# A change to a kernel

A Trainium2 kernel in raw Bass. Each change is traced through the code before it is run; then its result is given, and at the end why.

## The inputs

The reference program's inputs, by name, type and shape:

~~~text
x: float32 [3125, 256]
src: int32 [103125]
dst: int32 [103125]
edge_attr_64: float32 [103125, 64]
edge_type_6: int32 [103125]
edge_weight1: float32 [103125, 1]
node_type_3: int32 [3125]
L0_gnn_Wk: float32 [3, 256, 256]
L0_gnn_bk: float32 [3, 256]
L0_gnn_Wq: float32 [3, 256, 256]
L0_gnn_bq: float32 [3, 256]
L0_gnn_Wv: float32 [3, 256, 256]
L0_gnn_bv: float32 [3, 256]
L0_gnn_Wa: float32 [3, 256, 256]
L0_gnn_ba: float32 [3, 256]
L0_gnn_rel_pri: float32 [6, 4]
L0_gnn_rel_att: float32 [6, 4, 64, 64]
L0_gnn_rel_msg: float32 [6, 4, 64, 64]
L0_gnn_skip: float32 [3]
L0_gnn_ln_g: float32 [3, 256]
L0_gnn_ln_b: float32 [3, 256]
L1_gnn_W_node: float32 [256, 128]
L1_gnn_b_node: float32 [128]
L1_gnn_W_edge: float32 [256, 128]
L1_gnn_b_edge: float32 [128]
L1_gnn_W_mlp: float32 [128, 256]
L1_gnn_b_mlp: float32 [256]
L2_gnn_W1: float32 [320, 256]
L2_gnn_b1: float32 [256]
L2_gnn_W2: float32 [256, 256]
L2_gnn_b2: float32 [256]
L2_gnn_Wg: float32 [320, 256]
L2_gnn_bg: float32 [256]
L2_gnn_gamma: float32 [256]
L2_gnn_beta: float32 [256]
L3_gnn_W1: float32 [256, 256]
L3_gnn_a_src1: float32 [8, 32]
L3_gnn_a_dst1: float32 [8, 32]
L3_gnn_b1: float32 [256]
L3_gnn_W2: float32 [256, 256]
L3_gnn_a_src2: float32 [8, 32]
L3_gnn_a_dst2: float32 [8, 32]
L3_gnn_b2: float32 [256]
~~~

## The kernel

This version passes the check below. Parts that the changes do not touch are left out, as marked.

~~~python
from contextlib import ExitStack
import concourse.bass as bass
from concourse import mybir
F32 = mybir.dt.float32
# ... lines 5 to 10 stand in the diff
P = 128
D = 256
SLOTS = 8
SUPER = P * SLOTS
# ... lines 15 to 19 left out
U = 3
# ... lines 21 to 29 left out
UT = 2
# ... lines 31 to 33 left out
START = 16
LN_EPS = 1e-5
def ds(i, n):
    return bass.ds(i, n)
# ... lines 38 to 49 left out
def gnn(nc, a, out, n_nodes, n_edges):
    NPAD = a["x"].shape[0]
    EPAD = P * a["src"].shape[1]
    NB = NPAD // P
    NS = EPAD // SUPER
    NT = NS * SLOTS
    PAIRS = NS // 2
    GROUPS = NS // U
    TURNS = GROUPS // 2
# ... lines 59 to 64 left out
    def sb(ctx, name, shape, dt=F32):
        return ctx.enter_context(nc.sbuf_tensor(name, shape, dt))
    def ps(ctx, name, shape):
        return ctx.enter_context(nc.psum_tensor(name, shape, F32))
    def dram(name, shape):
        return nc.dram_tensor(name, shape, F32, kind="Internal").ap()
    serial = [0]
    class Stage:
# ... lines 73 to 93 left out
        def sb(self, name, shape, dt=F32):
            return sb(self.ctx, self.tag + name, shape, dt)
        def ps(self, name, shape):
            return ps(self.ctx, self.tag + name, shape)
# ... lines 98 to 102 left out
    type_rows_table = dram("type_rows_table", [TYPES, NPAD])
    dst_rel_table = dram("dst_rel_table", [P, NT + (U + 2) * SLOTS])
    first_table = dram("first_table", [P, NT])
# ... lines 106 to 111 stand in the diff
    rstd = sb(top, "rstd", [P, NB])
    nmr = sb(top, "nmr", [P, NB])
    ident = sb(top, "ident", [P, P])
    iota_row = sb(top, "iota_row", [P, P])
    ones_col = sb(top, "ones_col", [P, 1])
    minus_node = sb(top, "minus_node", [P, NB])
    work = sb(top, "work", [1, NS + 2 * U + 2, 4], I32)
    type_mask = sb(top, "type_mask", [P, TYPES, NB])
    ends = sb(top, "ends", [NS, 6, 2])
    typed_idx = sb(early, "typed_idx", [P, NT + UT * SLOTS], I32)
# ... lines 122 to 124 left out
    typed_work = sb(early, "typed_work", [1, NS + 2 * U + 2, 4], I32)
# ... lines 126 to 129 left out
    X = sb(hidden, "x_in", [P, NB, D])
    def block_of(b):
        return ds(b, 1)
# ... lines 133 to 139 stand in the diff
            ids_i = st.sb("ids_i", [P, NT], I32)
            dz = st.sb("dz", [P, NT])
            db = st.sb("db", [P, NT])
# ... lines 143 to 149 left out
            least = st.sb("least", [P, 2, NS])
            red = st.sb("red", [NS, 2])
            row = st.sb("row", [1, 10, NS])
# ... lines 153 to 158 stand in the diff
            begins = st.sb("begins", [NS, SUPER])
            pens = st.sb("pens", [NS, 3, SUPER], BF16)
            use = st.sb("use", [NS, 2, 2])
            minus_p = st.sb("minus_p", [P, 1])
            ends_cols = st.sb("ends_cols", [NS, 2, 2, P])
            nt_i = st.sb("nt_i", [P, NB], I32)
            nt3_i = st.sb("nt3_i", [TYPES, NPAD], I32)
            nt_f = st.sb("nt_f", [P, NB])
            nt3_f = st.sb("nt3_f", [TYPES, NPAD])
            col_i = st.sb("col_i", [P, 1], I32)
            iota_col = st.sb("iota_col", [P, 1])
            ones_row = st.sb("ones_row", [1, P])
            node_i = st.sb("node_i", [P, NB], I32)
            row128_i = st.sb("row128_i", [P, P], I32)
# ... lines 173 to 179 left out
            with nc.Block() as block:
                @block.sync
                def _(sp):
                    by_super = a["dst_row"][0:EPAD].rearrange("(s e) -> s e", e=SUPER)
                    sp.dma_start(dst_i[:, :], a["dst"]).then_inc(S["loads"], 16)
                    sp.dma_start(src_i[:, :], a["src"]).then_inc(S["loads"], 16)
                    sp.dma_start(type_i[:, :], a["etype"]).then_inc(S["loads"], 16)
                    sp.dma_start(dsc_i[:, 1:SUPER + 1], by_super).then_inc(S["loads"], 16)
                    sp.dma_start(X[:, :, :], a["x"].rearrange("(b p) d -> p b d", p=P)).then_inc(S["loads"], 16)
                    with nc.allow_non_contiguous_dma(reason="one node type per partition"):
                        sp.dma_start(nt_i[:, :], a["ntype"].rearrange("(b p) -> p b", p=P)).then_inc(S["loads"], 16)
                    sp.dma_start(nt3_i[:, :], a["ntype"].partition_broadcast(TYPES)).then_inc(S["loads"], 16)
                    sp.dma_start(row_i[:, 0, 0:1], a["dst_row"][0:1].unsqueeze(0)).then_inc(S["loads"], 16)
                    sp.dma_start(row_i[:, 1, 0:1], a["dst_row"][0:1].unsqueeze(0)).then_inc(S["loads"], 16)
                    sp.wait_ge(S["consts"], START + 1)
                    with nc.allow_non_contiguous_dma(reason="one edge per supertile"):
                      sp.dma_start(dsc_i[1:NS, 0:1], by_super[0:NS - 1, SUPER - 1:SUPER]).then_inc(S["edge_cols"], 16)
                      sp.dma_start(dsc_i[0:NS - 1, SUPER + 1:SUPER + 2], by_super[1:NS, 0:1]).then_inc(S["edge_cols"], 16)
                    sp.wait_ge(S["consts"], START + 9)
# ... lines 199 to 204 stand in the diff
                    sp.dma_start(pen_table[0:NS, :, :], pens[:, :, :]).then_inc(S["stored"], 16)
                    sp.dma_start(pen_table[NS:NS + 2 * U, :, :], pens[0:2 * U, :, :]).then_inc(S["stored"], 16)
                    sp.wait_ge(S["types_ready"], START + 1)
# ... lines 208 to 214 stand in the diff
                    nc.gpsimd.memset(dsc_i[:, 0:1], 0)
                    nc.gpsimd.memset(dsc_i[:, SUPER + 1:SUPER + 2], 0).then_inc(S["consts"], 1)
# ... lines 217 to 223 left out
                    nc.gpsimd.iota(ids_i[:, :].rearrange("p (s j) -> p s j", j=SLOTS), pattern=[[SUPER, NS], [P, SLOTS]],
                                   base=0, channel_multiplier=1).then_inc(S["consts"], 1)
                    nc.gpsimd.iota(sid_i[:, :], pattern=[[1, SUPER + 2]], base=-1,
                                   channel_multiplier=SUPER).then_inc(S["consts"], 1)
                    nc.gpsimd.memset(NODE[:, :, 0:SUM_W], 0.0).then_inc(S["consts"], 1)
                @block.vector
                def _(dve):
                    v = nc.vector
                    link = Link(dve, S["link_dve"])
                    dve.wait_ge(S["loads"], 16 * LOADS)
                    dve.wait_ge(S["edge_cols"], 32)
# ... lines 235 to 242 left out
                    v.tensor_scalar(minus_node[:, :], node_i[:, :], -1.0, None, ALU.mult)
# ... lines 244 to 257 left out
                    v.tensor_copy(typed_idx[:, 0:NT], tmp[:, :])
                    dve.wait_ge(S["t_ready"], START + 1)
# ... lines 260 to 265 stand in the diff
                    link(v.tensor_tensor(dsc[:, :], dsc[:, :], sid[:, :], ALU.add))
                    link(v.tensor_tensor(dsc[:, 0:SUPER], dsc[:, 0:SUPER], flag[:, :], ALU.add))
                    link(v.tensor_tensor(flag[:, :], dsc[:, 1:SUPER + 1], dsc[:, 0:SUPER], ALU.not_equal))
                    link(v.tensor_copy(begins[:, :], flag[:, :]))
                    v.memset(begins[:, 0:1], 1.0).then_inc(S["first_ready"], 1)
                    half = SUPER // 2
                    before, head = dsc[:, 0:half + 1:half], dsc[:, 1:half + 2:half]
                    tail, after = dsc[:, half:SUPER + 1:half], dsc[:, half + 1:SUPER + 2:half]
# ... lines 274 to 321 left out
                    v.tensor_tensor(by_tile(dst_rel[:, SLOTS:SLOTS + NT]), by_tile(db[:, :]), over_slots(psC[:, 0:NS]),
                                    ALU.subtract).then_inc(S["rel_ready"], 1)
# ... lines 324 to 354 left out
                    v.tensor_copy(by_tile(first[:, :]), psD[:, :].rearrange("p (j s) -> p s j", j=SLOTS)[:, 0:NS, :]
                                  ).then_inc(S["begins_ready"], 1)
# ... lines 357 to 416 left out
    def typed_tables():
        with Stage(("masks", "hm", "hT_ps", "hT", "qkv", "kv", "kvT_ps", "kvT", "rel", "rel_a", "rel_v",
# ... lines 419 to 444 left out
            with nc.Block() as block:
                @block.gpsimd
                def _(pool):
                    nc.gpsimd.memset(b_in[:, :], 0.0)
                    nc.gpsimd.memset(type_rows[:, :], 0.0).then_inc(S["zeroed"], 1)
                @block.sync
                def _(sp):
                    for t in range(TYPES):
                        sp.dma_start(mask_rows[:, t, :], type_rows_table[t, :].partition_broadcast(P)).then_inc(S["types_in"], 16)
# ... lines 454 to 458 left out
                    sp.wait_ge(S["zeroed"], START + 1)
# ... lines 460 to 463 left out
                    for h in range(H0):
# ... lines 465 to 468 left out
                        with nc.allow_non_contiguous_dma(reason="six priorities of a head"):
                            sp.dma_start(pri[half, h // 2, :],
                                         a["rel_pri"][:, h].partition_broadcast(64)).then_inc(S["rel_in"], 16)
                    with sp.Fori(0, NB) as b:
# ... lines 473 to 476 left out
                        sp.dma_start(q_table[ds(b * P, P), :], NODE[:, block_of(b), 0:D].squeeze(1)).then_inc(S["k_out"], 16)
                        sp.wait_ge(S["k_out"], 32 * b + 32)
                        sp.sem_inc(S["stored"], 1)
                    sp.wait_ge(S["k_out"], 32 * NB)
                @block.scalar
                def _(act):
# ... lines 483 to 487 left out
                    def finish_block(b, ahead):
# ... lines 489 to 494 left out
                        act.wait_ge(S["stored"], START + b)
# ... lines 496 to 506 left out
                def _(dve):
# ... lines 508 to 534 left out
                    def finish_block(b, ahead):
                        dve.wait_ge(S["qkv"], START + b + 1)
                        v.tensor_copy(kv[:, :], psY[:, D:3 * D]).then_inc(S["kv"], 1)
                        v.tensor_copy(NODE[:, block_of(b), 0:D].squeeze(1), psY[:, 0:D]).then_inc(S["kv"], 1)
                        if ahead:
                            mask_turned(b + 1)
                        dve.wait_ge(S["stored"], START + b)
# ... lines 542 to 607 left out
    def slot_rows_in(eng, slot, i):
        eng.wait_ge(slot_landed[slot], 16 * SLOTS * (i + 1 + TURNS * group_passes[0]))
# ... lines 610 to 635 left out
    def block_number(b):
        return nc.s_assert_within(b, 0, NB - 1, skip_runtime_bounds_check_because=BOUNDED)
# ... lines 638 to 666 left out
    def typed_pass():
        HALF = SLOTS // 2
        G = H0 * RELS
        HS = SUPER // 2
        WT = 2 * UT * H0
        BACK = WT + T_LANES
        with Stage(("idx_staged", "hotrow", "expanded", "x_hotrow", "x_expanded", "expand_read", "rows_read", "scored",
                    "to_scan_ps", "deltas", "exped", "totalled", "back_ps", "messages", "onehot", "x_onehot", "summed",
                    "x_summed", "opened", "x_opened", "ready", "zeroed", "link_dve", "link_act"),
                   ("dst0", "dst1", "q0", "q1", "xq", "pens_in", "acc0", "acc1", "x_acc", "open0", "open1", "ends_out")) as st:
# ... lines 677 to 683 stand in the diff
            xhot = st.sb("xhot", [P, SLOTS, P])
            q_rows = st.sb("q_rows", [P, UT, D])
# ... lines 686 to 733 left out
            with nc.Block() as block:
                @block.gpsimd
                def _(pool):
# ... lines 737 to 757 left out
                            hold(pool, held)
                            stage(q + 1, (g + 1) % PER_TURN)
# ... lines 760 to 766 stand in the diff
                    def query_rows(s, u):
                        _, _, low, _ = work_typed(sp, s + 1)
# ... lines 769 to 777 left out
                    def penalties(q):
                        for half in range(2):
                            for u in range(UT):
                                at = (half * UT + u) * G
                                sp.dma_start(pens[at:at + G, :, :],
                                             pen_table[ds(UT * q + u, 1), :, half * HS:(half + 1) * HS].squeeze(0).partition_broadcast(G)
                                             ).then_inc(S["pens_in"], 16)
                    def store(q, u):
# ... lines 786 to 794 left out
                        sp.dma_start(open_table[ds(s, 1), :, :].squeeze(0), outs[NQ:P, u, :]).then_inc(S[f"open{u}"], 16)
# ... lines 796 to 843 left out
                    for u in range(UT):
                        sp.wait_ge(S[f"open{u}"], 16 * T_GROUPS + 16)
                        sp.wait_ge(S[f"acc{u}"], 16 * T_GROUPS + 16)
                        sp.wait_ge(S[f"dst{u}"], 16 * (T_GROUPS + 2))
# ... lines 848 to 853 left out
                def _(dve):
# ... lines 855 to 951 left out
                    v.memset(zeros[:, :], 0.0).then_inc(S["zeroed"], 1)
# ... lines 953 to 968 left out
                def _(act):
                    link = Link(act, S["link_act"])
                    def rows_one_hot(out, u, low):
                        flat = out.rearrange("n j p -> n (j p)")
                        link(nc.scalar.activation(flat, dst_row[:, u, :], ACT.Square, bias=low))
                        return nc.scalar.activation(flat, flat, ACT.Relu, bias=ones_col[:, :], scale=-1.0)
                    def make_hotrow(q, u, landed):
                        s = UT * q + u
                        link.turn()
                        act.wait_ge(S[f"dst{u}"], landed)
                        act.wait_ge(S["expanded"], START + 2 * s - 2)
                        hold(act, held)
                        rows_one_hot(hotrow[:, u, :, :], u, minus_lo[:, ds(s, 1)]).then_inc(S["hotrow"], 1)
                    def make_hot(q, u):
# ... lines 983 to 985 left out
                        for j in range(SLOTS):
                            last = nc.scalar.activation(hot[:, u, j, :], iota_row[:, :], ACT.Square,
                                                        bias=minus_rel[:, ds(s * SLOTS + j, 1)])
# ... lines 989 to 991 left out
                    def make_extra_hotrows(q, u):
                        s = UT * q + u
                        more = more_of(act, s + 1)
                        link.turn()
                        with act.If(more):
                            x0, x1 = extras_typed(act, s + 1)
                            with act.Fori(x0, x1) as x:
                                link.turn()
                                act.wait_ge(S["x_expanded"], START + x)
                                hold(act, held)
                                link(nc.scalar.activation(x_low[:, :], minus_lo[:, ds(s, 1)], ACT.Identity, bias=x_shift[:, ds(window_number(x + 1 - x0), 1)]))
                                rows_one_hot(xhotrow[:, :, :], u, x_low[:, :]).then_inc(S["x_hotrow"], 1)
                                act.wait_ge(S["x_hotrow"], START + x + 1)
                                hold(act, held)
                        link.turn()
                        nc.scalar.copy(mark[:, u:u + 1], ones_col[:, :]).then_inc(S["rows_read"], 1)
# ... lines 1008 to 1052 left out
                def _(pe):
                    def expand(q, u):
                        s = UT * q + u
                        more = more_of(pe, s + 1)
                        def bring(onehots, queries, h, fresh):
                            for j in range(HALF):
                                last = nc.tensor.matmul(psE[h][:, j * D:(j + 1) * D], onehots[0:NQ, h * HALF + j, :],
                                                        queries, start=(fresh and j % 2 == 0), stop=True, skip_group_check=True)
                            return last
                        pe.wait_ge(S["hotrow"], START + s + 1)
                        pe.wait_ge(S[f"q{u}"], 16 * q + 16)
                        with pe.If(more):
                            for h in range(2):
                                pe.wait_ge(S["expand_read"], START + 2 * s + h - 1)
                                bring(hotrow[:, u, :, :], q_rows[0:NQ, u, :], h, True)
                            x0, x1 = extras_typed(pe, s + 1)
                            with pe.Fori(x0, x1) as x:
                                pe.wait_ge(S["x_hotrow"], START + x + 1)
                                pe.wait_ge(S["xq"], 16 * x + 16)
                                for h in range(2):
                                    last = bring(xhotrow, xq_rows[0:NQ, :], h, False)
                                last.then_inc(S["x_expanded"], 1)
                            for h in range(2):
                                nc.tensor.matmul(psE[h][:, 0:2], hotrow[0:NQ, u, h * HALF, :], zeros[0:NQ, :], start=False, stop=True,
                                                 skip_group_check=True).then_inc(S["expanded"], 1)
                        with pe.Else():
                            for h in range(2):
                                pe.wait_ge(S["expand_read"], START + 2 * s + h - 1)
                                bring(hotrow[:, u, :, :], q_rows[0:NQ, u, :], h, True).then_inc(S["expanded"], 1)
# ... lines 1082 to 1129 left out
                    pe.wait_ge(S["zeroed"], START + 1)
# ... lines 1131 to 1140 left out
    def typed_combine():
        G = H0 * RELS
        with Stage(("flags", "flag_rows", "coefs", "coef_cols", "comb", "hot", "summed", "added", "link_dve", "link_act",
# ... lines 1144 to 1160 left out
            with nc.Block() as block:
                @block.sync
                def _(sp):
                    sp.dma_start(NODE[:, :, 0:SUM_W], acc_table[0:NPAD, :].rearrange("(b p) d -> p b d", p=P)).then_inc(S["node_in"], 16)
                    with nc.allow_non_contiguous_dma(reason="first and last edge of a supertile"):
                        for half in range(2):
                            for u in range(UT):
                                at = (half * UT + u) * G
                                for n, tile in enumerate((end_max, end_sum)):
                                    sp.dma_start(tile[:, :, half, :].rearrange("g (q u) k -> g u q k", u=UT)[:, u, :, :],
                                                 ends_table[n, at:at + G, :, :]).then_inc(S["loads"], 16)
# ... lines 1172 to 1188 left out
                def _(dve):
                    v = nc.vector
                    link = Link(dve, S["link_dve"])
                    flat = "g s h n -> g (s h n)"
# ... lines 1193 to 1273 left out
    def weighted_pass(table):
        with Stage(("idx_staged", "onehot", "x_onehot", "summed", "x_summed", "x_added", "added", "link_dve")) as st:
# ... lines 1276 to 1283 left out
            with nc.Block() as block:
# ... lines 1285 to 1288 left out
                def _(dve):
# ... lines 1290 to 1299 left out
                    with dve.Fori(0, TURNS) as i:
                        for n in range(2 * U):
                            s = 2 * U * i + n
                            x0, x1, b0, more = work_of(dve, s + 1)
# ... lines 1304 to 1343 left out
    def edge_mlp_pass():
        with Stage(("onehot", "x_onehot", "pre_ps", "pre", "gate", "rT_ps", "rT", "core", "msg", "summed", "added", "x_summed",
# ... lines 1346 to 1374 left out
            with nc.Block() as block:
# ... lines 1376 to 1427 left out
                def _(dve):
# ... lines 1429 to 1438 left out
                    with dve.Fori(0, PAIRS) as i:
                        for u in range(2):
                            s = 2 * i + u
                            x0, x1, b0, more = work_of(dve, s)
# ... lines 1443 to 1577 left out
    def finish_typed():
        with Stage(("prep", "sk", "tm", "tT_ps", "tT", "trans", "h", "mixed", "var", "std", "norm_ready", "normed",
# ... lines 1580 to 1605 left out
            with nc.Block() as block:
# ... lines 1607 to 1617 left out
                def _(act):
# ... lines 1619 to 1628 left out
                    for b in range(NB):
# ... lines 1630 to 1634 left out
                        normed(act, h[:, block_of(b), :].squeeze(1), b).then_inc(S["h"], 1)
# ... lines 1636 to 1638 left out
                    for b in range(NB):
                        nc.scalar.activation(NODE[:, block_of(b), 0:D].squeeze(1), NODE[:, block_of(b), 0:D].squeeze(1),
                                             ACT.Identity, bias=shift[:, ds(b, 1)], scale=rs[:, ds(b, 1)]).then_inc(S["normed"], 1)
# ... lines 1642 to 1721 left out
    def store_normed():
        with Stage(("h",), ("h_out",)) as st:
            S = st.sem
            h = st.sb("h", [P, NB, D])
            with nc.Block() as block:
                @block.scalar
                def _(act):
                    with act.Fori(0, NB) as b:
                        normed(act, h[:, block_of(b), :].squeeze(1), b).then_inc(S["h"], 1)
                @block.sync
                def _(sp):
                    with sp.Fori(0, NB) as b:
                        sp.wait_ge(S["h"], START + b + 1)
                        sp.dma_start(h_table[ds(b * P, P), :], h[:, block_of(b), :].squeeze(1)).then_inc(S["h_out"], 16)
                    sp.wait_ge(S["h_out"], 16 * NB)
    def finish_weighted():
        with Stage(("h", "hT_ps", "hT", "hid_ps", "hid", "y", "update", "added"), ("w_in",)) as st:
# ... lines 1739 to 1750 left out
            with nc.Block() as block:
                @block.sync
                def _(sp):
# ... lines 1754 to 1756 left out
                    sp.dma_start(bm[:, :], a["l1_bm"].partition_broadcast(P)).then_inc(S["w_in"], 16)
# ... lines 1758 to 1778 left out
                        v.tensor_tensor(upd[:, b % 3, :], psY[b % 2][:, 0:D], bm[:, :], ALU.add).then_inc(S["update"], 1)
# ... lines 1780 to 1821 left out
    def edge_mlp_table():
        with Stage(("h", "hT_ps", "hT", "y", "rows"), ("w_in", "r_out")) as st:
            S = st.sem
            w = st.sb("w", [P, 2, 2 * D])
            bias = st.sb("bias", [P, 2 * D])
# ... lines 1827 to 1831 left out
            with nc.Block() as block:
                @block.sync
                def _(sp):
                    for n, (wn, bn) in enumerate((("l2_w1", "l2_b1"), ("l2_wg", "l2_bg"))):
                        sp.dma_start(w[:, :, n * D:(n + 1) * D], a[wn][0:D, :].rearrange("(c p) d -> p c d", p=P)).then_inc(S["w_in"], 16)
                        sp.dma_start(bias[:, n * D:(n + 1) * D], a[bn].partition_broadcast(P)).then_inc(S["w_in"], 16)
                    with sp.Fori(0, NB) as b:
                        sp.wait_ge(S["rows"], START + b + 1)
                        sp.dma_start(p_table[ds(b * P, P), :], r[:, block_of(b), :].squeeze(1)).then_inc(S["r_out"], 16)
# ... lines 1841 to 1878 left out
    def finish_edge_mlp():
        with Stage(("h", "var", "std", "norm_ready", "normed", "link_dve"), ("w_in",)) as st:
# ... lines 1881 to 1891 left out
            with nc.Block() as block:
                @block.sync
                def _(sp):
                    sp.dma_start(g[:, :], a["l2_gamma"].partition_broadcast(P)).then_inc(S["w_in"], 16)
                    sp.dma_start(be[:, :], a["l2_beta"].partition_broadcast(P)).then_inc(S["w_in"], 16)
                @block.scalar
                def _(act):
                    with act.Fori(0, NB) as b:
                        normed(act, h[:, block_of(b), :].squeeze(1), b).then_inc(S["h"], 1)
# ... lines 1901 to 1903 left out
                    with act.Fori(0, NB) as b:
                        nc.scalar.activation(h[:, block_of(b), :].squeeze(1), NODE[:, block_of(b), 0:D].squeeze(1),
                                             ACT.Identity, bias=shift[:, ds(b, 1)], scale=rs[:, ds(b, 1)]).then_inc(S["normed"], 1)
# ... lines 1907 to 1925 left out
    def gat_tables(layer, dst_alpha, dst_split, elu_source):
        with Stage(("h", "low", "low_exp", "elu", "hT_ps", "hT", "y", "rows", "weighed", "alphas", "link_dve"), ("w_in", "r_out")) as st:
# ... lines 1928 to 1938 left out
            with nc.Block() as block:
                @block.sync
                def _(sp):
                    sp.dma_start(w[:, :, :], a[f"l3_w{layer}"].rearrange("(c p) d -> p c d", p=P)).then_inc(S["w_in"], 16)
                    for n, name in enumerate(("src", "dst")):
                        sp.dma_start(asd[:, n, :], a[f"l3_a_{name}{layer}"].rearrange("h c -> (h c)").partition_broadcast(P)).then_inc(S["w_in"], 16)
                    with sp.Fori(0, NB) as b:
                        sp.wait_ge(S["alphas"], START + b + 1)
                        sp.dma_start(g_table[layer - 1][ds(b * P, P), :], r[:, block_of(b), :].squeeze(1)).then_inc(S["r_out"], 16)
                    sp.wait_ge(S["r_out"], 16 * NB)
                @block.scalar
                def _(act):
# ... lines 1951 to 1954 left out
                    def take_block(b):
                        act.wait_ge(S["hT_ps"], START + max(b - 1, 0))
                        if elu_source:
                            nc.scalar.copy(h[:, b % 2, :].rearrange("p (h c) -> p h c", h=H3),
                                           sums[:, block_of(b), :, :].squeeze(1)).then_inc(S["h"], 1)
                        else:
                            normed(act, h[:, b % 2, :], b).then_inc(S["h"], 1)
                    def copy_rows(b):
                        act.wait_ge(S["y"], START + b + 1)
                        nc.scalar.copy(r[:, block_of(b), 0:D].squeeze(1), psY[b % 2][:, 0:D]).then_inc(S["rows"], 1)
# ... lines 1965 to 2025 left out
                        last.then_inc(S["y"], 1)
    def gat_pass(layer, dst_split):
# ... lines 2028 to 2039 stand in the diff
            xhot = st.sb("xhot", [P, SLOTS, P])
            msg = st.sb("msg", [P, U, SLOTS, MSG_W])
            pens = st.sb("pens", [LANES, 2, 2, SUPER], BF16)
            seg = st.sb("seg", [LANES, SUPER])
# ... lines 2044 to 2056 left out
            psX = st.ps("psX", [P, SUPER])
# ... lines 2058 to 2067 left out
            with nc.Block() as block:
                @block.gpsimd
                def _(pool):
# ... lines 2071 to 2104 stand in the diff
                def _(dve):
                    v = nc.vector
                    link = Link(dve, S["link_dve"])
# ... lines 2108 to 2119 left out
                    def raise_max(sums, b, count):
                        best_b = best[:, ds(b, 1), :].squeeze(1)
# ... lines 2122 to 2125 left out
                    def add_scaled(sums, b, count):
                        at = NODE[:, ds(b, 1), :].squeeze(1).rearrange("p (h c) -> p h c", h=H3)
# ... lines 2128 to 2133 left out
                    def combine(s, n, ahead, ahead_u, block):
                        b0, more = block
# ... lines 2136 to 2196 left out
                    def group(i, g, ahead, blocks):
# ... lines 2198 to 2203 left out
                        if ahead:
                            segment_maxima(i + g, 1 - g)
                        combine(s + 1, (g + 1) % 2, s + U + 1, 1, blocks[1])
                        if ahead:
                            differences(i + g, 1 - g)
                        combine(s + 2, g % 2, s + U + 2, 2, blocks[2])
                        if ahead:
# ... lines 2211 to 2214 left out
                    v.memset(zeros[:, :].bitcast(F32), 0.0).then_inc(S["zeroed"], 1)
# ... lines 2216 to 2222 left out
                    with dve.Fori(0, TURNS - 1) as i:
                        for g in range(2):
                            group(i, g, True, blocks_of(dve, 6 * i + U * g + 1, U))
                    group(TURNS - 1, 0, True, blocks_of(dve, 6 * TURNS - 5, U))
                    group(TURNS - 1, 1, False, blocks_of(dve, 6 * TURNS - 2, U))
# ... lines 2228 to 2246 stand in the diff
                                x0, x1 = extras_of(act, U * q + u + 1)
                                with act.Fori(x0, x1) as x:
# ... lines 2249 to 2255 stand in the diff
                        link.turn()
                        act.wait_ge(delta, turn)
                        nc.scalar.activation(low[:, 0, :], dm[:, :], ACT.Relu)
# ... lines 2259 to 2279 left out
                        act.wait_ge(S["onehot"], START + 6 * i + U * g + U)
                        nc.scalar.activation(group_view(psU), diff[:, g, :, :, :], ACT.Exp).then_inc(S["weights"], 1)
# ... lines 2282 to 2311 stand in the diff
                    for g in range(2):
                        group(TURNS - 1, g, False, g == 1)
                @block.tensor
                def _(pe):
# ... lines 2316 to 2322 left out
                    def expand(q, u):
                        s = U * q + u
                        (b0, _), = blocks_of(pe, s + 1)
                        pe.wait_ge(S["hotrow"], START + s + 1)
                        if u == 0:
                            pe.wait_ge(S["scored"], START + q)
                        bring(u, hotrow[:, u, :, :], block_number(b0), u == 0).then_inc(S["expanded"], 1)
                    def expand_extras(q):
                        blocks = blocks_of(pe, U * q + 1, U)
                        for u in range(U):
                            b0, more = blocks[u]
                            with pe.If(more):
                                x0, x1 = extras_of(pe, U * q + u + 1)
                                with pe.Fori(x0, x1) as x:
                                    pe.wait_ge(S["x_hotrow"], START + x + 1)
                                    bring(u, xhotrow, block_number(b0 + 1 + x - x0), False).then_inc(S["x_expanded"], 1)
                        nc.tensor.matmul(psE[:, 0:2], none[:, :], zeros[:, :], start=False, stop=True,
                                         skip_group_check=True).then_inc(S["ready"], 1)
# ... lines 2341 to 2369 left out
                                                       ident[0:LANES, 0:LANES])
                        last.then_inc(S["back_ps"], 1)
# ... lines 2372 to 2379 stand in the diff
                            turn_scores(q + 1)
                        scatter_extra(s, 0)
                        if next_rows:
                            expand(q + 2, 0)
                        scatter(s + 2, 2, g % 2)
                        if next_scores:
                            turn_back(q + 1)
# ... lines 2387 to 2396 stand in the diff
                    turn_scores(0)
# ... lines 2398 to 2403 stand in the diff
                    group(TURNS - 1, 0, True, False)
                    group(TURNS - 1, 1, False, False)
    def gat_normalise(layer, last_layer):
        with Stage(("link_dve", "done"), ("w_in", "stored")) as st:
# ... lines 2408 to 2412 left out
            bias = bb[:, :].rearrange("p (h c) -> p h c", h=H3).unsqueeze(1).to_broadcast([P, NB, H3, HW3 - 1])
            with nc.Block() as block:
                @block.sync
                def _(sp):
                    sp.dma_start(bb[:, :], a[f"l3_b{layer}"].partition_broadcast(P)).then_inc(S["w_in"], 16)
                    if last_layer:
                        full = n_nodes // P
                        sp.wait_ge(S["done"], START + 1)
                        sp.dma_start(out[0:full * P, :].rearrange("(b p) d -> p b d", p=P), X[:, 0:full, :]).then_inc(S["stored"], 16)
                        if n_nodes > full * P:
                            sp.dma_start(out[full * P:n_nodes, :], X[0:n_nodes - full * P, full, :]).then_inc(S["stored"], 16)
                        sp.wait_ge(S["stored"], 16 + 16 * (n_nodes > full * P))
                @block.vector
                def _(dve):
                    v = nc.vector
                    link = Link(dve, S["link_dve"])
# ... lines 2429 to 2512 left out
~~~

## The check

Each version is built for the chip and then run in the instruction-level simulator with its race detector on. The run must end, and the outputs must be finite and agree with the reference within bounds. A version can fail by a data race, a semaphore race, a deadlock, NaN or inf, wrong values, a read of memory that it has not written, or a refusal by the build. The simulator fills memory that was never written with NaN and refuses most reads of bytes that still belong to an earlier tile.

## Change 1, to the kernel above

~~~diff
--- before.py
+++ after.py
@@ -5,6 +5,7 @@
 F32R = mybir.dt.float32r
 BF16 = mybir.dt.bfloat16
 I32 = mybir.dt.int32
+U16 = mybir.dt.uint16
 ALU = mybir.AluOpType
 ACT = mybir.ActivationFunctionType
 AX = mybir.AxisListType
@@ -106,6 +107,8 @@
     h_table = dram("h_table", [NPAD, D])
     p_table = dram("p_table", [NPAD, 2 * D])
     g_table = [dram(f"g_table{n}", [NPAD, D + H3]) for n in range(2)]
+    ROWS = a["dst_row"].shape[0] // SUPER
+    dst_table = nc.dram_tensor("dst_table", [ROWS, SUPER], U16, kind="Internal").ap()
     pen_table = nc.dram_tensor("pen_table", [NS + 2 * U, 3, SUPER], BF16, kind="Internal").ap()
     NODE = sb(top, "node_values", [P, NB, ACC_W])
     mean_var = sb(top, "mean_var", [P, NB, 2])
@@ -133,7 +136,7 @@
     def prepare():
         with Stage(("consts", "stats_ready", "t_ready", "red_ready", "row_ready", "lo_ready",
                     "lo_wide", "first_ready", "first_cols", "pens_ready", "ends_ready", "ends_wide", "types_ready",
-                    "rel_ready", "begins_ready", "link_dve", "link_pool"), ("loads", "edge_cols", "stored")) as st:
+                    "rel_ready", "begins_ready", "short_ready", "link_dve", "link_pool"), ("loads", "edge_cols", "stored")) as st:
             dst_i = st.sb("dst_i", [P, NT], I32)
             type_i = st.sb("type_i", [P, NT], I32)
             src_i = st.sb("src_i", [P, NT], I32)
@@ -153,6 +156,7 @@
             row_i = st.sb("row_i", [1, 2, NS], I32)
             dsc_i = st.sb("dsc_i", [NS, SUPER + 2], I32)
             dsc = st.sb("dsc", [NS, SUPER + 2])
+            dst_short = st.sb("dst_short", [NS, SUPER], U16)
             sid_i = st.sb("sid_i", [NS, SUPER + 2], I32)
             sid = st.sb("sid", [NS, SUPER + 2])
             flag = st.sb("flag", [NS, SUPER])
@@ -199,6 +203,9 @@
                     sp.dma_start(acc_table[0:NPAD, :].rearrange("(b p) d -> p b d", p=P), NODE[:, :, 0:SUM_W]).then_inc(S["stored"], 16)
                     sp.dma_start(acc_table[NPAD:NPAD + P, :], NODE[:, 0, 0:SUM_W]).then_inc(S["stored"], 16)
                     sp.dma_start(q_table[NPAD:NPAD + P, :], NODE[:, 0, 0:D]).then_inc(S["stored"], 16)
+                    sp.wait_ge(S["short_ready"], START + 1)
+                    sp.dma_start(dst_table[0:NS, :], dst_short[:, :]).then_inc(S["stored"], 16)
+                    sp.dma_start(dst_table[NS:ROWS, :], dst_short[0:ROWS - NS, :]).then_inc(S["stored"], 16)
                     sp.wait_ge(S["rel_ready"], START + 1)
                     sp.dma_start(dst_rel_table[:, :], dst_rel[:, :]).then_inc(S["stored"], 16)
                     sp.wait_ge(S["pens_ready"], START + 1)
@@ -208,7 +215,7 @@
                     sp.dma_start(type_rows_table[:, :], nt3_f[:, :]).then_inc(S["stored"], 16)
                     sp.wait_ge(S["begins_ready"], START + 1)
                     sp.dma_start(first_table[:, :], first[:, :]).then_inc(S["stored"], 16)
-                    sp.wait_ge(S["stored"], 16 * 8)
+                    sp.wait_ge(S["stored"], 16 * 10)
                 @block.gpsimd
                 def _(pool):
                     link = Link(pool, S["link_pool"])
@@ -260,6 +267,7 @@
                     v.tensor_reduce(red[:, 0:1], psA[0:NS, 0:P], AX.X, ALU.min)
                     v.tensor_reduce(red[:, 1:2], psA[0:NS, P:2 * P], AX.X, ALU.max).then_inc(S["red_ready"], 1)
                     link(v.tensor_copy(sid[:, :], sid_i[:, :]))
+                    v.tensor_copy(dst_short[:, :], dsc_i[:, 1:SUPER + 1]).then_inc(S["short_ready"], 1)
                     v.tensor_copy(dsc[:, :], dsc_i[:, :])
                     link(v.tensor_scalar(flag[:, :], sid[:, 0:SUPER], 0.0, FAR, ALU.is_lt, ALU.mult))
                     link(v.tensor_scalar(sid[:, :], sid[:, :], float(n_edges), FAR, ALU.is_ge, ALU.mult))
@@ -677,7 +685,7 @@
             S = st.sem
             rows = st.sb("rows", [P, T_SLOTS, SLOTS, KV_W])
             stage_idx = st.sb("stage_idx", [P, T_SLOTS // UT, UT * SLOTS], I32)
-            dst_row = st.sb("dst_row", [P, UT, SUPER], I32)
+            dst_row = st.sb("dst_row", [P, UT, SUPER], U16)
             hotrow = st.sb("hotrow", [P, UT, SLOTS, P])
             xhotrow = st.sb("xhotrow", [P, SLOTS, P])
             hot = st.sb("hot", [P, UT, SLOTS, P])
@@ -760,7 +768,7 @@
                     group(T_GROUPS, 0)
                 @block.sync
                 def _(sp):
-                    by_super = a["dst_row"].rearrange("(s e) -> s e", e=SUPER)
+                    by_super = dst_table
                     def dst_rows(s, u):
                         sp.dma_start(dst_row[:, u, :], by_super[ds(s, 1), :].squeeze(0).partition_broadcast(P)
                                      ).then_inc(S[f"dst{u}"], 16)
@@ -2028,12 +2036,12 @@
         with Stage(("idx_staged", "scored", "hotrow", "expanded", "x_hotrow", "x_expanded", "to_scan_ps",
                     "scanned", "back_ps", "diffed", "weights", "messages", "msg_cols", "onehot", "summed", "delta", "factors",
                     "combined", "rows_read", "zeroed", "ready", "x_onehot", "x_summed", "x_delta", "x_factors", "x_combined", "link_dve", "link_act"),
-                   ("dst0", "dst1", "dst2", "pens0", "pens1")) as st:
+                   (*(f"dst{n}" for n in range(2 * U)), "pens0", "pens1")) as st:
             S = st.sem
             LANES = U * H3
             rows = st.sb("rows", [P, 2 * U, SLOTS, GAT_W])
             stage_idx = st.sb("stage_idx", [P, 2, U * SLOTS], I32)
-            dst_row = st.sb("dst_row", [P, U, SUPER], I32)
+            dst_row = st.sb("dst_row", [P, 2, U, SUPER], U16)
             hotrow = st.sb("hotrow", [P, U, SLOTS, P], F32R)
             xhotrow = st.sb("xhotrow", [P, SLOTS, P], F32R)
             hot = st.sb("hot", [P, U, SLOTS, P])
@@ -2071,34 +2079,33 @@
                     gather_groups(pool, S, g_table[layer - 1], src_idx, rows, stage_idx, S["messages"], 5, S["scored"], 1)
                 @block.sync
                 def _(sp):
-                    by_super = a["dst_row"].rearrange("(s e) -> s e", e=SUPER)
-                    def dst_rows(s, u):
-                        sp.dma_start(dst_row[:, u, :], by_super[ds(s, 1), :].squeeze(0).partition_broadcast(P)
-                                     ).then_inc(S[f"dst{u}"], 16)
+                    by_super = dst_table
+                    def group_rows(q, g):
+                        for u in range(U):
+                            sp.dma_start(dst_row[:, g, u, :], by_super[ds(U * q + u, 1), :].squeeze(0).partition_broadcast(P)
+                                         ).then_inc(S[f"dst{U * g + u}"], 16)
                     def penalties(q, g):
                         for u in range(U):
                             sp.dma_start(pens[u * H3:(u + 1) * H3, g, :, :],
                                          pen_table[ds(U * q + u, 1), 0:2, :].squeeze(0).partition_broadcast(H3)
                                          ).then_inc(S[f"pens{g}"], 16)
-                    def group_rows(q):
-                        for u in range(U):
-                            dst_rows(U * q + u, u)
-                    group_rows(0)
                     for g in range(2):
+                        group_rows(g, g)
                         penalties(g, g)
                     sp.wait_ge(S["rows_read"], START + 1)
-                    group_rows(1)
+                    group_rows(2, 0)
                     sp.wait_ge(S["scanned"], START + 1)
                     penalties(2, 0)
                     with sp.Fori(0, TURNS - 1) as i:
                         for g in range(2):
                             q = 2 * i + g
                             sp.wait_ge(S["rows_read"], START + q + 2)
-                            group_rows(q + 2)
+                            group_rows(q + 3, 1 - g)
                             sp.wait_ge(S["scanned"], START + q + 2)
                             penalties(q + 3, 1 - g)
                     for u in range(U):
-                        sp.wait_ge(S[f"dst{u}"], 16 * GROUPS)
+                        sp.wait_ge(S[f"dst{u}"], 16 * TURNS + 16)
+                        sp.wait_ge(S[f"dst{U + u}"], 16 * TURNS)
                     sp.wait_ge(S["pens0"], 16 * U * TURNS + 16 * U)
                     sp.wait_ge(S["pens1"], 16 * U * TURNS)
                 @block.vector
@@ -2228,19 +2235,20 @@
                 @block.scalar
                 def _(act):
                     link = Link(act, S["link_act"])
-                    def rows_one_hot(out, u, b):
+                    def rows_one_hot(out, g, u, b):
                         flat = out.rearrange("n j p -> n (j p)")
-                        link(nc.scalar.activation(flat, dst_row[:, u, :], ACT.Square, bias=minus_node[:, ds(b, 1)]))
+                        link(nc.scalar.activation(flat, dst_row[:, g, u, :], ACT.Square, bias=minus_node[:, ds(b, 1)]))
                         return nc.scalar.activation(flat, flat, ACT.Relu, bias=ones_col[:, :], scale=-1.0)
-                    def make_hotrow(q, u):
-                        s = U * q + u
+                    def make_hotrow(i, g, u):
+                        s = 6 * i + U * g + u
                         (b0, _), = blocks_of(act, s + 1)
                         link.turn()
-                        act.wait_ge(S[f"dst{u}"], 16 * q + 16)
+                        act.wait_ge(S[f"dst{U * g + u}"], 16 * i + 16)
                         act.wait_ge(S["expanded"], START + s - 2)
                         hold(act, held)
-                        rows_one_hot(hotrow[:, u, :, :], u, block_number(b0)).then_inc(S["hotrow"], 1)
-                    def make_extra_hotrows(q):
+                        rows_one_hot(hotrow[:, u, :, :], g, u, block_number(b0)).then_inc(S["hotrow"], 1)
+                    def make_extra_hotrows(i, g):
+                        q = 2 * i + g
                         for u in range(U):
                             (b0, more), = blocks_of(act, U * q + u + 1)
                             with act.If(more):
@@ -2249,7 +2257,7 @@
                                     link.turn()
                                     act.wait_ge(S["x_expanded"], START + x)
                                     hold(act, held)
-                                    rows_one_hot(xhotrow[:, :, :], u, block_number(b0 + 1 + x - x0)).then_inc(S["x_hotrow"], 1)
+                                    rows_one_hot(xhotrow[:, :, :], g, u, block_number(b0 + 1 + x - x0)).then_inc(S["x_hotrow"], 1)
                             link.turn()
                         nc.scalar.copy(mark[:, :], ones_col[:, :]).then_inc(S["rows_read"], 1)
                     def factors(delta, turn, count):
@@ -2282,30 +2290,27 @@
                     def group(i, g, ahead, last=False):
                         q = 2 * i + g
                         s = 6 * i + U * g
+                        if ahead:
+                            make_hotrow(i + 1, g, 0)
+                            make_hotrow(i + 1, g, 1)
                         make_factors(s)
                         if ahead:
-                            make_hotrow(q + 2, 0)
-                        if ahead:
-                            make_hotrow(q + 2, 1)
+                            make_hotrow(i + 1, g, 2)
                         make_factors(s + 1)
                         if ahead:
-                            make_hotrow(q + 2, 2)
+                            make_extra_hotrows(i + 1, g)
                         make_factors(s + 2)
                         if not last:
                             weights(i + g, 1 - g)
                             for u in range(U):
                                 message_columns(i + g, 1 - g, u)
-                        if ahead:
-                            make_extra_hotrows(q + 2)
-                    for q in range(2):
+                    for g in range(2):
                         for u in range(U):
-                            make_hotrow(q, u)
-                        if q == 0:
-                            make_extra_hotrows(q)
+                            make_hotrow(0, g, u)
+                        make_extra_hotrows(0, g)
                     weights(0, 0)
                     for u in range(U):
                         message_columns(0, 0, u)
-                    make_extra_hotrows(1)
                     with act.Fori(0, TURNS - 1) as i:
                         for g in range(2):
                             group(i, g, True)
@@ -2372,8 +2377,6 @@
                     def group(i, g, next_scores, next_rows):
                         q = 2 * i + g
                         s = 6 * i + U * g
-                        if next_scores:
-                            expand_extras(q + 1)
                         scatter(s, 0, g % 2)
                         scatter(s + 1, 1, (g + 1) % 2)
                         if next_scores:
@@ -2387,10 +2390,9 @@
                         scatter_extra(s + 1, 1)
                         if next_rows:
                             expand(q + 2, 1)
+                            expand(q + 2, 2)
+                            expand_extras(q + 2)
                         scatter_extra(s + 2, 2)
-                        if next_rows:
-                            expand(q + 2, 2)
-                    pe.wait_ge(S["zeroed"], START + 1)
                     for u in range(U):
                         expand(0, u)
                     expand_extras(0)
@@ -2398,6 +2400,7 @@
                     turn_back(0)
                     for u in range(U):
                         expand(1, u)
+                    expand_extras(1)
                     with pe.Fori(0, TURNS - 1) as i:
                         for g in range(2):
                             group(i, g, True, True)
~~~

### Trace

1. Hunks in order.
 - `U16` is defined.
 - `dst_table` [ROWS, SUPER] U16 is added in DRAM.
 - `prepare` gains semaphore `short_ready` and tile `dst_short` [NS, SUPER] U16.
 - sync gains a wait and two stores; the final wait goes from 16*8 to 16*10.
 - DVE gains a copy of `dsc_i[:, 1:SUPER + 1]` into `dst_short`.
 - `typed_pass`: `dst_row` becomes U16 and is loaded from `dst_table`.
 - `gat_pass`: six `dst` semaphores, and `dst_row` becomes [P, 2, U, SUPER] U16.
 - Its sync loads by parity g, one group further ahead.
 - ACT: `rows_one_hot`, `make_hotrow` and `make_extra_hotrows` take g. Extras move before the last factors, and in the prologue before `weights`.
 - PE: `expand_extras` moves from q+1 at the group's start to q+2 after the three expands. `pe.wait_ge(S["zeroed"], START + 1)` goes. `expand_extras(1)` joins the prologue.

2. Who writes `dst_short` before it is stored? The DVE copy follows `dve.wait_ge(S["loads"], 16 * LOADS)` and the `edge_cols` wait, and its columns 1..1024 come from the `by_super` load. Sync waits `short_ready` >= START+1 before both stores. Stores on `stored`: acc two, q one, short two, rel one, pens two, types one, first one, which is 10. The wait of 160 is the full sum.

3. Are the extra rows in range? `ROWS` comes from the same `dst_row` array the typed pass indexed. Its final wait is 16*(T_GROUPS+2), and with UT=2 it reaches beyond NS. In the GAT pass the last load is q+3 with q = 2(TURNS-2)+1, so group 2*TURNS = GROUPS, rows NS..NS+2. If T_GROUPS is NS/2, the typed pass reached NS+3, so ROWS is at least NS+4; that definition is not printed. The filler rows come from `dst_short[0:ROWS - NS]`, finite values for rows past the real supertiles.

4. Is U16 legal as an activation input? Both operands are SBUF, so the PSUM four-byte write rule does not come in. The values are node numbers; the filler destination's value is not printed. In `gat_pass` the tile was 3*1024*4 = 12288 bytes and is now 2*3*1024*2 = 12288, no growth. `prepare` grows by 2048 bytes per partition; its total cannot be formed.

5. Can sync overwrite a `dst_row` slot still being read? Loads 0 and 1 fill slots 0 and 1. `group_rows(2, 0)` waits `rows_read` START+1, incremented after the extras of group 0. At i=0, g=0 it waits START+2 and loads group 3 into slot 1, whose reader was group 1. At i=0, g=1 it waits START+3 and loads group 4 into slot 0, whose reader was group 2. In general q+3 follows the reading of q+1 in the same slot. Each semaphore has only one load in flight, as its next load follows the readers.

6. Do the counts match? Slot 0 receives groups 0 and 2, then one per loop trip: TURNS+1 loads, matching `16 * TURNS + 16`. Slot 1 receives 1 + (TURNS-1) = TURNS. ACT waits 16*i+16 for group 2i+g: group 2 needs 32 on `dst0`, the second load. All agree.

7. Could the moved extras deadlock? In group q, ACT makes hotrows q+2: u=0, u=1, factors s, u=2, factors s+1, extras q+2, factors s+2. The u=2 wait is `expanded` START+s+6, which is supertiles through s+5, done by PE in the previous group. Inside the extras ACT waits for `x_expanded`. PE reaches `expand_extras(q + 2)` after `scatter_extra(s + 1, 1)`, and ACT has already given factors s+1. `scatter_extra(s + 2, 2)` follows on PE, and ACT's factors s+2 follow on ACT, so no circle shows. In the prologue PE needs hotrows 3..5, which ACT makes before `make_extra_hotrows(0, 1)`, and `scored` START+1 from DVE. ACT's `weights(0, 0)` comes later, but `turn_back(0)` precedes the weights in data flow. The DVE bodies are left out, so this is only as far as the printed lines go.

8. Do groups of extras total right? Prologue 2, loop 2(TURNS-1), last turn none: GROUPS on both ACT and PE. The `psE` write for u=0 is still behind `pe.wait_ge(S["scored"], START + q)`.

9. What did the removed PE wait guard? DVE runs `v.memset(zeros[:, :].bitcast(F32), 0.0).then_inc(S["zeroed"], 1)` inside the same block. PE reads it in `nc.tensor.matmul(psE[:, 0:2], none[:, :], zeros[:, :], ...)` at the end of `expand_extras(0)`. Is another edge from DVE to PE present before that?
 - `expand(0, 0)` waits `hotrow` START+1 and `scored` START+0. The latter is the base value and needs no increment, so it orders nothing.
 - `expand(0, 1)` and `expand(0, 2)` wait `hotrow` START+2 and START+3, incremented by ACT.

10. Does ACT carry a DVE edge? `make_hotrow(0, 0, u)` waits `dst0..2` >= 16, from DMA, and `expanded` START-2, START-1, START, all already met. `link` on ACT uses `link_act`. The DMA side of these loads waits for nothing before issuing. If extras exist, `x_hotrow` is again ACT's, with `x_expanded` from PE. So the memset reaches the first zeros matmul through no printed semaphore. Engines run independently and meet only through semaphores, as the Trainium skill's architecture overview states; an early memset is merely likely to be first in time.

11. Could unseen lines restore it? PE lines 2316 to 2322 hold `bring` and perhaps setup; no wait on `zeroed` is printed there. The typed pass keeps its own `pe.wait_ge(S["zeroed"], START + 1)`, but that stage's semaphore and tile are separate.

12. Ranking. The U16 table, slot rotation and counts close. The unordered pair, DVE's write of `zeros` against PE's read in `expand_extras(0)`, exists on every schedule, and comes before any later `scored` wait. The memset is short and early while the read comes after a DMA and activations, so stale or NaN data is less likely than a report from the race detector. The forecast is a data race on `zeros` in the first `gat_pass`.

Verdict before the run: it fails with a data race (chance of passing: 12 in 100).

### Result

The version failed with a data race.

~~~text
RaceCondition: Single-core race (core 0)
READ(st17_zeros) without proper synchronization with prior op WRITE(st17_zeros) which is DVE instruction #6688, but this READ is only synchronized with DVE instructions through #6684.
Prior Instruction I-13882 : DVE Memset out=[dt.float32@st17_zeros_set:[[2, 128], [1, 2]]] mode=Const constant=0  update:S[st17_zeroed]++1
Current Instruction I-17724 :  PE Matmult out=[dt.float32@st17_psE_set:[[512, 128], [1, 2]]] in=[dt.float32r@st17_zeros_set:[[2, 128], [1, 2]], dt.float32r@st17_none_set:[[128, 128], [1, 128]]] start_tensor_calc=False stop_tensor_calc=True tile_size=(128, 128) tile_position=(0, 0)  update:S[st17_ready]++1
~~~

## Trying a fix

Steps 9 and 10 found this fault. The message's write is the DVE memset of `st17_zeros`, #6688, which increments `st17_zeroed`; its read is the PE matmul closing `expand_extras`, ordered only through DVE #6684. Restoring the deleted `zeroed` wait before the PE prologue supplies the missing edge.

~~~diff
--- before.py
+++ after.py
@@ -2394,4 +2394,5 @@
                             expand_extras(q + 2)
                         scatter_extra(s + 2, 2)
+                    pe.wait_ge(S["zeroed"], START + 1)
                     for u in range(U):
                         expand(0, u)
~~~

The PE now waits for the memset's own increment of `zeroed` before any `expand`, so every read of `zeros` follows the write. The same wait stood there in the passing kernel, so it should add no circle. What remains is a second fault the race hid: the extras moved ahead of the left-out DVE and PE bodies. The slot counts close in the printed lines, so a pass is likely. Chance of passing: 84 in 100.

The patched version passed the check.

The run confirms the cause and the restored order; the patched version was not run on a chip. The patch cures the fault. PE's first `expand` now also waits for the memset, although the first printed read of `zeros` comes later, in `expand_extras(0)`, so that start is given up. The wait could also stand just before `expand_extras(0)`, which no run tested. The forecast's risk rested on left-out bodies, as it says.

## Why change 1 failed

The rule is the check's own, with the Trainium skill's architecture overview behind it: a read needs synchronisation with the prior write, and engines run separately and meet only through semaphores. Before the change, `pe.wait_ge(S["zeroed"], START + 1)` ahead of the first `expand` protected every PE read of `zeros` in `gat_pass`.

On a chip nothing orders the pair either, though the memset would likely finish first. Damage also depends on the bytes left in `zeros` and on the contents of `none`, which no printed line shows: not run, unclear.

The trace in hindsight. The forecast was right. Steps 9 and 10 decided it: they paired the memset with the matmul and looked for another edge from DVE. Recounted, these hold: ten increments make 160, both `dst_row` shapes take 12288 bytes, and `dst0` gets TURNS+1 loads.

Step 11 rested on unseen PE lines; the message settles that they hold no wait that covers the memset. Step 3 rested on the unprinted T_GROUPS. Step 7 guessed at the DVE bodies and at `turn_back(0)` preceding `weights`. The patched version keeps the table, slot rotation and moved extras, so the simulator accepts those; it settles nothing about the chip.

To carry over. When a change drops a wait, find the write its semaphore announced and the first read of that tile. Then check that a remaining wait needs a real increment that signals that write's completion, since a wait for START + 0 orders nothing.
